# A change to a kernel

A Trainium2 kernel in raw Bass. Each change is traced through the code before it is run; then its result is given, and at the end why.

## The inputs

From the reference program:

~~~python
kernel_name = 'mk_adaln_d1_jaxref_r8_e23f24'
_drawn_inputs = setup_inputs
def setup_inputs(seed: int=0):
    np.random.seed(seed)
    _w = jnp.asarray
    def _L0_attn_setup():
        import jax, jax.numpy as jnp
        import numpy as np
        HIDDEN = 128
        B, S = (8, 256)
        key = jax.random.key(seed)
        k_in, k_w, k_b = jax.random.split(key, 3)
        inputs = jax.random.normal(k_in, (B, S, HIDDEN), dtype=jnp.float32)
        Wq = jax.random.normal(k_w, (HIDDEN, HIDDEN), dtype=jnp.float32) / np.sqrt(HIDDEN)
        bq = jax.random.normal(k_b, (HIDDEN,), dtype=jnp.float32) * 0.01
        return {'inputs': inputs, 'Wq': Wq, 'bq': bq}
    _L0_attn_in = _L0_attn_setup()
    def _L0_ffn_setup():
        import jax, jax.numpy as jnp
        import numpy as np
        B, S, H, FFN, E = (2, 256, 128, 512, 8)
        key = jax.random.key(seed)
        k0, k1, k2, k3 = jax.random.split(key, 4)
        return {'hidden_states': jax.random.normal(k0, (B, S, H), dtype=jnp.float32), 'Wr': jax.random.normal(k1, (H, E), dtype=jnp.float32) * 0.02, 'br': jnp.zeros((E,), dtype=jnp.float32), 'W1': jax.random.normal(k2, (E, H, FFN), dtype=jnp.float32) * 0.02, 'W2': jax.random.normal(k3, (E, FFN, H), dtype=jnp.float32) * 0.02}
    _L0_ffn_in = _L0_ffn_setup()
    _L0_c = _w((lambda *s: np.random.randn(*s).astype(np.float32) * 0.05)(16, 128))
    _L0_wmod = _w((lambda *s: np.random.randn(*s).astype(np.float32) * 0.05)(128, 6 * 128) * 128 ** (-0.5))
    _d = {'L0_attn_inputs': _L0_attn_in['inputs'], 'L0_attn_Wq': _L0_attn_in['Wq'], 'L0_attn_bq': _L0_attn_in['bq'], 'L0_ffn_Wr': _L0_ffn_in['Wr'], 'L0_ffn_br': _L0_ffn_in['br'], 'L0_ffn_W1': _L0_ffn_in['W1'], 'L0_ffn_W2': _L0_ffn_in['W2'], 'L0_c': _L0_c, 'L0_wmod': _L0_wmod}
    _x0 = _d['L0_attn_inputs']
    _d['L0_attn_inputs'] = jax.random.normal(jax.random.fold_in(jax.random.key(seed), 1), (16, 512, 128), dtype=_x0.dtype)
    del _x0
    return _d
def setup_inputs(seed=0):
    import zlib
    import numpy as np
    out = dict(_drawn_inputs(seed))
    spreads = {'L0_ffn_br': (0.0, 0.8)}
    factors = {'L0_attn_bq': 8.0, 'L0_ffn_Wr': 8.0, 'L0_ffn_W1': 7.475, 'L0_ffn_W2': 7.415}
    for name, (base, spread) in spreads.items():
        noise = np.random.default_rng([zlib.crc32(name.encode()), seed]).standard_normal(out[name].shape)
        drawn = base * np.exp(spread * noise) if base else spread * noise
        out[name] = jnp.asarray(drawn.astype(out[name].dtype))
    for name, factor in factors.items():
        out[name] = (out[name] * factor).astype(out[name].dtype)
    return out
~~~

## The kernel

This version passes the check below. Parts that the changes do not touch are left out, as marked.

~~~python
from collections import namedtuple
from contextlib import ExitStack
import concourse.bass as bass
from concourse import mybir
P = 128
F32 = mybir.dt.float32
F32R = mybir.dt.float32r
BF16 = mybir.dt.bfloat16
I32 = mybir.dt.int32
ALU = mybir.AluOpType
ACT = mybir.ActivationFunctionType
AX_X = mybir.AxisListType.X
EPS = 1e-5
PAYLOADS = 5
X_TILES = 6
Batch = namedtuple("Batch", "n p h q r x xr")
def batch_at(n):
    return Batch(n, n % 2, n // 2, n % PAYLOADS, n // PAYLOADS, n % X_TILES, n // X_TILES)
def adaln_block(nc, x_in, Wq, bq, Wr, br, W1, W2, c_in, wmod, out):
    B, S, H = x_in.shape
    E, _, F = W1.shape
    J = S // P
    KF = F // P
    N = B * S
    ROOT = float(H) ** -0.25
    ROW = 3 * H + 4
    ROW_X1, ROW_GATE, ROW_ID, ROW_PROB = H, 2 * H, 3 * H, 3 * H + 1
    TOK = 2 * P
    REGION = N + TOK
    FULL, HALVES = N // TOK, E - 1
    TILES = FULL + HALVES
    RING = 6
    EARLY = 2 * RING
    EARLY_AFTER = B - 6
    assert (EARLY_AFTER * S - E * (TOK - 1) + TOK - 1) // TOK >= EARLY
    REST = FULL - EARLY
    SEGS = 3 * E
    NO_TAIL = (N - E * (TOK - 1) + TOK - 1) // TOK
    assert EARLY + E <= NO_TAIL <= FULL
    assert H == P and J == 4 and F == 512
    rows_dram = nc.dram_tensor("sorted_rows", [E * REGION + TOK, ROW], F32).ap()
    gates_dram = nc.dram_tensor("stored_gates", [B, 2 * H], F32).ap()
    x_view = x_in.rearrange("b (p j) h -> b p (j h)", j=J)
    out_rows = out.rearrange("b s h -> (b s) h")
    with ExitStack() as ctx:
        def sb(name, shape, dt=F32):
            return ctx.enter_context(nc.sbuf_tensor(name, shape, dt))
        def sem(name):
            return ctx.enter_context(nc.semaphore(name))
        scores = [ctx.enter_context(nc.psum_tensor(f"scores{n}", [P, 512], F32)) for n in range(2)]
        flipped = [ctx.enter_context(nc.psum_tensor(f"flipped{n}", [P, 512], F32)) for n in range(2)]
        mixed = [ctx.enter_context(nc.psum_tensor(f"mixed{n}", [P, 512], F32)) for n in range(2)]
        side = [ctx.enter_context(nc.psum_tensor(f"side{n}", [P, 512], F32)) for n in range(2)]
        ident = sb("ident", [P, P])
        upper = sb("upper", [P, P], BF16)
        ones = sb("ones", [P, P], BF16)
# ... lines 57 to 63 left out
        tile_no = sb("tile_no", [1, TILES])
        pad_rows = sb("pad_rows", [P, ROW])
        wq_sb = sb("wq_sb", [P, H])
        bq_sb = sb("bq_sb", [P, 1])
        bq_root = sb("bq_root", [P, 1])
        wr_sb = sb("wr_sb", [P, E])
        br_sb = sb("br_sb", [P, E])
        w1_parts = sb("w1_parts", [P, E, 2, F], F32R)
        up_slot = sb("up_slot", [P, 2, 2, F], F32R)
        down_slot = sb("down_slot", [P, 3, KF, H])
        w2_sb = sb("w2_sb", [P, E * F])
        cond = sb("cond", [B, H])
        cond_e = sb("cond_e", [B, H])
        cond_d = sb("cond_d", [B, H])
        cond_s = sb("cond_s", [B, H])
        silu = sb("silu", [B, H])
        silu_t = sb("silu_t", [P, B])
        wmod_sb = sb("wmod_sb", [P, 6 * H])
        shift1 = sb("shift1", [P, B])
        scale1 = sb("scale1", [P, B])
        shift2 = sb("shift2", [P, B])
        scale2 = sb("scale2", [P, B])
        gate_rows = sb("gate_rows", [B, 2 * H])
        gate_sign = sb("gate_sign", [B, 2 * H])
        gate_neg = sb("gate_neg", [B, 2 * H])
        gate_size = sb("gate_size", [B, 2 * H])
        gate1 = sb("gate1", [P, 2, H])
        x_tile = sb("x_tile", [P, X_TILES, J, H])
        stats1 = sb("stats1", [P, 2, J, 6])
# ... lines 93 to 176 left out
        f_hi = sb("f_hi", [P, 2, TOK], F32R)
        f_lo = sb("f_lo", [P, 2, TOK], F32R)
        hidden = sb("hidden", [P, 2, KF, TOK])
        tokens = sb("tokens", [P, RING, 2], I32)
        gated = sb("gated", [P, 2, 2, H])
        s_consts = sem("s_consts")
        s_pool = sem("s_pool")
        cond_loaded = sem("cond_loaded")
        s_small = sem("s_small")
        s_small2 = sem("s_small2")
        s_dve0 = sem("s_dve0")
        s_cond_e = sem("s_cond_e")
        s_silu = sem("s_silu")
        s_silu_tp = sem("s_silu_tp")
        s_silu_t = sem("s_silu_t")
        s_cols = sem("s_cols")
        s_rowsp = sem("s_rowsp")
        s_mod = sem("s_mod")
        s_mod_dram = sem("s_mod_dram")
        s_pad0 = sem("s_pad0")
        x_loaded = [sem(f"x_loaded{n}") for n in range(X_TILES)]
        gate1_loaded = [sem(f"gate1_loaded{n}") for n in range(2)]
        gate2_loaded = [sem(f"gate2_loaded{n}") for n in range(PAYLOADS)]
        w1_loaded = sem("w1_loaded")
        w2_loaded = sem("w2_loaded")
        w1_split = sem("w1_split")
# ... lines 203 to 271 left out
        def wait(eng, s, value):
            if value > 0:
                eng.wait_ge(s, value)
        def real(b):
            return 0 <= b.n < B
        def attention_slots(slot):
            for k in range(-2, B):
                slot(k)
        def ffn_slots(slot, first):
            for k in range(first, TILES + 1):
                slot(k)
        def real_tile(t):
            return 0 <= t < TILES
        HALF_TILES = range(TILES - 2 * HALVES + 1, TILES, 2)
        def parts(t):
            return 1 if t in HALF_TILES else 2
        def halves_till(t):
            return sum(n < t for n in HALF_TILES)
        def scattered_till(t):
            return sum(16 * parts(n) for n in range(t % RING, t, RING))
        W1_SPLITS = {k: range(k * E // 2, (k + 1) * E // 2) for k in range(2)}
        block = ctx.enter_context(nc.Block())
        @block.sync
        def _(sp):
            def row(b):
                return slice(b.n, b.n + 1)
            def load_x(b):
                if not real(b):
                    return
                wait(sp, x1_ready, J * (b.n - X_TILES + 1))
                sp.dma_start(x_tile[:, b.x:b.x + 1, :, :].rearrange("p b j h -> p b (j h)"),
                             x_view[row(b)].rearrange("b p f -> p b f")
                             ).then_inc(x_loaded[b.x], 16)
            def load_gate1(b):
                if not real(b):
                    return
                wait(sp, v_ready, b.n - 1)
                sp.dma_start(gate1[:, b.p:b.p + 1, :], gates_dram[row(b), 0:H].unsqueeze(0).to_broadcast([P, 1, H])
                             ).then_inc(gate1_loaded[b.p], 16)
            def load_gate2(b):
                if not real(b):
                    return
                wait(sp, scattered[b.q], 16 * J * b.r)
                sp.dma_start(payload[:, b.q, :, ROW_GATE:ROW_GATE + H],
                             gates_dram[row(b), H:2 * H].unsqueeze(1).to_broadcast([P, J, H])
                             ).then_inc(gate2_loaded[b.q], 16)
            load_x(batch_at(0))
            sp.dma_start(wmod_sb[:], wmod).then_inc(s_small2, 16)
            load_x(batch_at(1))
            sp.wait_ge(s_mod, 1)
            sp.dma_start(gates_dram, gate_rows[:]).then_inc(s_mod_dram, 16)
            sp.wait_ge(s_mod_dram, 16)
            def slot(k):
                load_x(batch_at(k + 4))
                load_gate2(batch_at(k))
                load_gate1(batch_at(k + 2))
                if k == -1:
                    sp.dma_start(w1_parts[:, :, 1, :].bitcast(F32), W1.rearrange("e h f -> h e f")
                                 ).then_inc(w1_loaded, 16)
                if k == B - 6:
                    sp.dma_start(w2_sb[:].rearrange("p (e k h) -> p e k h", e=E, k=KF),
                                 W2.rearrange("e (k p) h -> p e k h", p=P)).then_inc(w2_loaded, 16)
            def tile_at(first):
                return rows_dram[bass.ds(first, TOK), :].rearrange("(u p) r -> p u r", p=P)
            def load_early(t):
                wait(sp, y_ready, t - RING + 1)
                first = sp.value_load(early_row[0:1, t:t + 1], min_val=0, max_val=E * REGION)
                sp.dma_start(rows[:, t % RING, :, :], tile_at(first)).then_inc(rows_loaded[t % RING], 16)
            def load(t):
                wait(sp, y_ready, t - RING + 1)
                if parts(t) == 1:
                    n = halves_till(t)
                    first = sp.value_load(half_row[0:1, n:n + 1], min_val=0, max_val=E * REGION)
                    sp.dma_start(rows[:, t % RING, 0, :], rows_dram[bass.ds(first, P), :]
                                 ).then_inc(rows_loaded[t % RING], 16)
                else:
                    n = t - EARLY - halves_till(t)
                    first = sp.value_load(tile_row[0:1, n:n + 1], min_val=0, max_val=E * REGION)
                    sp.dma_start(rows[:, t % RING, :, :], tile_at(first)).then_inc(rows_loaded[t % RING], 16)
            def pad(e):
                first = sp.value_load(tail_row[0:1, e:e + 1], min_val=0, max_val=(E - 1) * REGION + N)
                sp.dma_start(tile_at(first), pad_rows[:].unsqueeze(1).to_broadcast([P, 2, ROW])
                             ).then_inc(tails_filled, 16)
            for k in range(-2, B - 2):
                slot(k)
            sp.wait_ge(s_pad0, 2)
            sp.dma_start(rows_dram[E * REGION:, :].rearrange("(u p) r -> p u r", p=P),
                         pad_rows[:].unsqueeze(1).to_broadcast([P, 2, ROW])).then_inc(tails_filled, 16)
            for k in range(B - 2, B):
                slot(k)
# ... lines 362 to 374 left out
            for t in range(EARLY, TILES):
                if t == NO_TAIL:
                    sp.wait_ge(tails_filled, 16 * (E + 1))
                if t == HALF_TILES[0]:
                    sp.wait_ge(half_plan_ready, 1)
                load(t)
                if t - EARLY < E:
                    pad(t - EARLY)
            for k in range(TILES, TILES + RING):
                sp.wait_ge(y_scattered[k % RING], scattered_till(k))
        @block.tensor
        def _(pe):
            pe.wait_ge(s_silu, 1)
            pe.wait_ge(s_consts, 1)
            nc.tensor.transpose(side[0][:, 0:B], silu[:], ident[0:B, 0:B]).then_inc(s_silu_tp, 1)
            pe.wait_ge(s_silu_t, 1)
            pe.wait_ge(s_small2, 16)
            for n, part in enumerate((0, 1, 3, 4)):
                last = nc.tensor.matmul(mixed[0][:, n * B:(n + 1) * B], wmod_sb[:, part * H:(part + 1) * H],
                                        silu_t[:], start=True, stop=True)
            last.then_inc(s_cols, 1)
            def flip_xn(b):
                if not real(b):
                    return
                wait(pe, xn_ready, b.n)
                wait(pe, v_ready, b.n)
                for j in range(J):
                    if b.n == 0:
                        pe.wait_ge((xn0_act, xn0_dve)[j // 2], j % 2 + 1)
                    last = nc.tensor.transpose(side[1][:, j * P:(j + 1) * P], xn[:, j, :], ident[:])
                last.then_inc(xn_flipped, 1)
                if b.n == 0:
                    gate_products()
            def gate_products():
                for n, part in enumerate((2, 5)):
                    last = nc.tensor.matmul(mixed[1][0:B, n * H:(n + 1) * H], silu_t[:],
                                            wmod_sb[:, part * H:(part + 1) * H], start=True, stop=True)
                last.then_inc(s_rowsp, 1)
            def project(b):
                if not real(b):
                    return
                pe.wait_ge(h_ready, b.n + 1)
                if b.n == 0:
                    pe.wait_ge(s_small, 64)
                nc.tensor.matmul(side[1][:], wq_sb[:], h_t[:], start=True, stop=True).then_inc(q_projected, 1)
            def flip_v(b):
                if not real(b):
                    return
                pe.wait_ge(q_ready, b.n + 1)
                pe.wait_ge(q_hi_ready, b.n + 1)
                for j in range(J):
                    last = nc.tensor.transpose(side[1][:, j * P:(j + 1) * P],
                                               q_t[:, b.p, j * P:(j + 1) * P], ident[:])
                last.then_inc(v_flipped, 1)
            def score(b, j):
                if not real(b):
                    return
                if j == 0:
                    pe.wait_ge(q_split, b.n + 1)
                wait(pe, exp_done, J * b.n + j - 1)
                mine = slice(j * P, (j + 1) * P)
                o = scores[j % 2][:]
                nc.tensor.matmul(o, q_lo[:, b.p, mine], q_hi[:, b.p, :], start=True, stop=False)
                nc.tensor.matmul(o, q_hi[:, b.p, mine], q_lo[:, b.p, :], start=False, stop=False)
                nc.tensor.matmul(o, q_hi[:, b.p, mine], q_hi[:, b.p, :], start=False, stop=True
                                 ).then_inc(scores_ready, 1)
            def flip_probs(b, j):
                if not real(b):
                    return
                pe.wait_ge(exp_done, J * b.n + j + 1)
                wait(pe, probs_t_ready, J * b.n + j - 1)
                for k in range(J):
                    last = nc.tensor.transpose(flipped[j % 2][:, k * P:(k + 1) * P],
                                               probs[:, j % 2, k * P:(k + 1) * P], ident[:])
                last.then_inc(probs_flipped, 1)
            def mix(b, j):
                if not real(b):
                    return
                pe.wait_ge(probs_t_ready, J * b.n + j + 1)
                if j == 0:
                    pe.wait_ge(v_ready, b.n + 1)
                wait(pe, x1_ready, J * b.n + j - 1)
                for k in range(J):
                    last = nc.tensor.matmul(mixed[j % 2][:, 0:H], probs_t[:, j % 2, k * P:(k + 1) * P],
                                            v_sb[:, b.p, k, :], start=(k == 0), stop=(k == J - 1))
                last.then_inc(attn_done, 1)
            def flip_xn2(b):
                if not real(b):
                    return
                pe.wait_ge(xn2_ready, b.n + 1)
                if b.n > 0:
                    pe.wait_ge(place_link, 3 * (b.n - 1) + 1)
                for j in range(J):
                    last = nc.tensor.transpose(side[0][:, j * P:(j + 1) * P], xn2[:, j, :], ident[:])
                last.then_inc(xn2_flipped, 1)
            def router(b):
                if not real(b):
                    return
                pe.wait_ge(h2t_ready, b.n + 1)
                for j in range(J):
                    last = nc.tensor.matmul(side[0][:, j * E:(j + 1) * E], h2_t[:, j * P:(j + 1) * P],
                                            wr_sb[:], start=True, stop=True)
                last.then_inc(logits_ready, 1)
            def flip_h2(b):
                if not real(b):
                    return
                pe.wait_ge(logit_ready, b.n + 1)
                for j in range(J):
                    last = nc.tensor.transpose(side[0][:, j * P:(j + 1) * P], h2_t[:, j * P:(j + 1) * P],
                                               ident[:])
                last.then_inc(h2_flipped, 1)
            def places(b):
# ... lines 487 to 491 left out
                if b.n == EARLY_AFTER:
                    nc.tensor.matmul(side[0][:, J * E:J * E + E], ones[:], seen[:], start=True, stop=True)
                o = side[0][:, 0:J * E].rearrange("p (j e) -> p j e", e=E)
                nc.tensor.matmul(o, upper[:], mask[:], start=True, stop=False)
                nc.tensor.matmul(o, ones[:], seen[:].unsqueeze(1).to_broadcast([P, J, E]),
                                 start=False, stop=False)
                for d in range(1, J):
                    last = nc.tensor.matmul(o[:, d:J, :], ones[:], mask[:, 0:J - d, :],
                                            start=False, stop=(d == J - 1))
                last.then_inc(places_ready, 1)
            def flip_rows(t):
                if not real_tile(t):
                    return
                pe.wait_ge(rows_loaded[t % RING], 16 * (t // RING + 1))
                if t == 0:
                    pe.wait_ge(v_ready, B)
                wait(pe, f_split, t)
                for u in range(parts(t)):
                    last = nc.tensor.transpose(side[1][:, u * P:(u + 1) * P], rows[:, t % RING, u, 0:H], ident[:])
                last.then_inc(f_flipped, 1)
            def up(t):
# ... lines 513 to 523 left out
                for f in range(KF):
                    bank = (scores, flipped)[t % 2][f // chunks]
                    o = bank[:, (f % chunks) * width:(f % chunks + 1) * width]
                    hi = up_slot[:, t % 2, 0, f * P:(f + 1) * P]
                    lo = up_slot[:, t % 2, 1, f * P:(f + 1) * P]
                    nc.tensor.matmul(o, hi, f_lo[:, t % 2, 0:width], start=True, stop=False)
                    nc.tensor.matmul(o, lo, f_hi[:, t % 2, 0:width], start=False, stop=False)
                    last = nc.tensor.matmul(o, hi, f_hi[:, t % 2, 0:width], start=False, stop=True)
                    if f % chunks == chunks - 1:
                        last.then_inc(up_done, chunks // 2)
            def down(t):
# ... lines 535 to 541 left out
                for u in range(parts(t)):
                    for f in range(KF):
                        last = nc.tensor.matmul(mixed[t % 2][:, u * H:(u + 1) * H],
                                                hidden[:, t % 2, f, u * P:(u + 1) * P],
                                                down_slot[:, t % 3, f, :], start=(f == 0), stop=(f == KF - 1))
                last.then_inc(down_done, 1)
            def slot(k):
                before2, before, now, after, after2 = (batch_at(k + d) for d in range(-2, 3))
                ending = k == B - 1
                score(now, 1)
                flip_probs(now, 0)
                mix(before, 3)
                project(after)
                if ending:
                    flip_rows(0)
                score(now, 2)
                router(before2)
                flip_probs(now, 1)
                mix(now, 0)
                score(now, 3)
                flip_v(after)
                flip_h2(before2)
                if ending:
                    flip_rows(1)
                flip_probs(now, 2)
                mix(now, 1)
                score(after, 0)
                flip_probs(now, 3)
                places(before2)
                if ending:
                    up(0)
                mix(now, 2)
                flip_xn(after2)
                flip_xn2(before)
            attention_slots(slot)
            def ffn_slot(k):
                flip_rows(k + 2)
                up(k + 1)
                down(k)
# ... lines 581 to 595 left out
            up(3)
            places(last_one)
            flip_rows(4)
            down(3)
            pe.wait_ge(seen_ready, B + 1)
            nc.tensor.matmul(side[0][:, 0:E], ones[:], seen[:], start=True, stop=True).then_inc(counts_ready, 1)
            flip_rows(5)
            up(4)
            ffn_slots(ffn_slot, 4)
        @block.scalar
        def _(act):
            act.dma_start(cond[:], c_in).then_inc(cond_loaded, 16)
            act.wait_ge(cond_loaded, 16)
            nc.scalar.activation(cond_e[:], cond[:], ACT.Exp, scale=-1.0).then_inc(s_cond_e, 1)
            act.dma_start(wq_sb[:], Wq).then_inc(s_small, 16)
            act.dma_start(bq_sb[:], bq.rearrange("(p a) -> p a", a=1)).then_inc(s_small, 16)
            act.dma_start(wr_sb[:], Wr).then_inc(s_small, 16)
            act.dma_start(br_sb[:], br.rearrange("(a e) -> a e", a=1).to_broadcast([P, E])).then_inc(s_small, 16)
            def normalize1(b):
                if not real(b):
                    return
                act.wait_ge(offset1_ready, b.n + 1)
                act.wait_ge(x_loaded[b.x], 16 * (b.xr + 1))
                wait(act, xn_flipped, b.n)
                for j in range(J // 2 if b.n == 0 else J):
                    last = nc.scalar.activation(xn[:, j, :], x_tile[:, b.x, j, :], ACT.Identity,
                                                bias=offset1[:, b.p, j:j + 1], scale=rstd1[:, b.p, j:j + 1])
                    if b.n == 0:
                        last.then_inc(xn0_act, 1)
                if b.n > 0:
                    last.then_inc(xn_ready, 1)
            def input_t(b):
                if not real(b):
                    return
                act.wait_ge(xn_flipped, b.n + 1)
                if b.n == 0:
                    act.wait_ge(s_dve0, 6)
                wait(act, q_projected, b.n)
                col = slice(b.n, b.n + 1)
                nc.scalar.activation(h_t[:], side[1][:], ACT.Identity, bias=shift1[:, col],
                                     scale=scale1[:, col]).then_inc(h_ready, 1)
            def query(b):
                if not real(b):
                    return
                act.wait_ge(q_projected, b.n + 1)
                if b.n == 0:
                    act.wait_ge(s_small, 64)
                wait(act, q_split, b.n - 1)
                wait(act, v_ready, b.n - 1)
                nc.scalar.activation(q_t[:, b.p, :], side[1][:], ACT.Identity, bias=bq_sb[:, 0:1]
                                     ).then_inc(q_ready, 1)
                if b.n == 0:
                    act.wait_ge(bias_ready, 1)
                nc.scalar.activation(q_hi[:, b.p, :], side[1][:], ACT.Identity, bias=bq_root[:, 0:1], scale=ROOT
                                     ).then_inc(q_hi_ready, 1)
            def exps(b, j):
                if not real(b):
                    return
                act.wait_ge(max_found, J * b.n + j + 1)
                wait(act, probs_flipped, J * b.n + j - 1)
                wait(act, x1_ready, J * (b.n - 2) + j + 1)
                c = b.p * J + j
                nc.scalar.activation(probs[:, j % 2, :], scores[j % 2][:], ACT.Exp, bias=row_max[:, c:c + 1],
                                     accum_out=den[:, c:c + 1]).then_inc(exp_done, 1)
            def copy_probs(b, j):
                if not real(b):
                    return
                act.wait_ge(probs_flipped, J * b.n + j + 1)
                wait(act, attn_done, J * b.n + j - 1)
                nc.scalar.activation(probs_t[:, j % 2, :], flipped[j % 2][:], ACT.Copy).then_inc(probs_t_ready, 1)
            def router_input(b):
                if not real(b):
                    return
                act.wait_ge(xn2_flipped, b.n + 1)
                wait(act, h2_flipped, b.n)
                col = slice(b.n, b.n + 1)
                nc.scalar.activation(h2_t[:], side[0][:], ACT.Identity, bias=shift2[:, col],
                                     scale=scale2[:, col]).then_inc(h2t_ready, 1)
            def ffn_input(b):
                if not real(b):
                    return
                act.wait_ge(h2_flipped, b.n + 1)
                wait(act, scattered[b.q], 16 * J * b.r)
                nc.scalar.activation(payload[:, b.q, :, 0:H], side[0][:].rearrange("p (j h) -> p j h", j=J),
                                     ACT.Copy).then_inc(h2_ready, 1)
            def logit_exp(b):
                if not real(b):
                    return
                act.wait_ge(logit_ready, b.n + 1)
                nc.scalar.activation(logit_e[:], logit[:], ACT.Exp, scale=-1.0).then_inc(logit_e_ready, 1)
            def split_w1_hi(e):
                act.wait_ge(w1_loaded, 16)
                nc.scalar.activation(w1_parts[:, e, 0, :], w1_parts[:, e, 1, :].bitcast(F32), ACT.Copy).then_inc(w1_half, 1)
            def split_hi(t):
                if not real_tile(t):
                    return
                act.wait_ge(f_flipped, t + 1)
                wait(act, up_done, 2 * (t - 1))
                nc.scalar.activation(f_hi[:, t % 2, 0:P * parts(t)], side[1][:, 0:P * parts(t)], ACT.Copy).then_inc(f_hi_ready, 1)
            def gelu(t):
                if not real_tile(t):
                    return
                if parts(t) == 1:
                    act.wait_ge(up_done, 2 * t + 2)
                    act.wait_ge(down_done, t - 1)
                    nc.scalar.activation(hidden[:, t % 2, :, 0:P], (scores, flipped)[t % 2][0][:].rearrange(
                        "p (f t) -> p f t", f=KF), ACT.Gelu).then_inc(gelu_done, 2)
                    return
                for half in range(2):
# ... lines 705 to 707 left out
                    nc.scalar.activation(hidden[:, t % 2, 2 * half:2 * half + 2, :].rearrange("p f t -> p (f t)"),
                                         (scores, flipped)[t % 2][half][:], ACT.Gelu).then_inc(gelu_done, 1)
            def slot(k):
                before2, before, now, after, after2 = (batch_at(k + d) for d in range(-2, 3))
                ending = k == B - 1
                exps(now, 1)
                copy_probs(now, 0)
                query(after)
                if ending:
                    split_hi(0)
                exps(now, 2)
                copy_probs(now, 1)
                logit_exp(before2)
                exps(now, 3)
                ffn_input(before2)
                if ending:
                    split_hi(1)
                copy_probs(now, 2)
                normalize1(after2)
                exps(after, 0)
                copy_probs(now, 3)
                if ending:
                    gelu(0)
                input_t(after2)
                router_input(before)
                for e in W1_SPLITS.get(k, ()):
                    split_w1_hi(e)
            attention_slots(slot)
            def ffn_slot(k):
                split_hi(k + 2)
                gelu(k + 1)
# ... lines 739 to 752 left out
        def _(dve):
            def ln1(b):
                if not real(b):
                    return
                wait(dve, x_loaded[b.x], 16 * (b.xr + 1))
                for j in range(J):
                    nc.vector.bn_stats(stats1[:, b.p, j, :], x_tile[:, b.x, j, :]).then_inc(ln1_stats, 1)
                for j in range(J):
                    wait(dve, ln1_stats, J * b.n + j + 1)
                    nc.vector.bn_aggr(moments1[:, b.p, j, :], stats1[:, b.p, j, :]).then_inc(ln1_moments, 1)
            def variance1(b):
                if not real(b):
                    return
                dve.wait_ge(ln1_moments, J * b.n + J)
                nc.vector.tensor_scalar_mul(neg_mean1[:, b.p, :], moments1[:, b.p, :, 0], -1.0)
                nc.vector.tensor_scalar_add(var1[:, b.p, :], moments1[:, b.p, :, 1], EPS).then_inc(var1_ready, 1)
            dve.wait_ge(s_cond_e, 1)
            nc.vector.tensor_scalar_add(cond_d[:], cond_e[:], 1.0).then_inc(s_dve0, 1)
            dve.wait_ge(s_dve0, 1)
            nc.vector.reciprocal(cond_s[:], cond_d[:]).then_inc(s_dve0, 1)
            dve.wait_ge(s_dve0, 2)
            nc.vector.tensor_tensor(silu[:], cond[:], cond_s[:], ALU.mult).then_inc(s_silu, 1)
            ln1(batch_at(0))
            variance1(batch_at(0))
            dve.wait_ge(s_silu_tp, 1)
            nc.vector.tensor_copy(silu_t[:], side[0][:, 0:B]).then_inc(s_silu_t, 1)
            ln1(batch_at(1))
            dve.wait_ge(offset1_ready, 1)
            for j in range(J // 2, J):
                nc.vector.tensor_scalar(xn[:, j, :], x_tile[:, 0, j, :], rstd1[:, 0, j:j + 1], offset1[:, 0, j:j + 1],
                                        ALU.mult, ALU.add).then_inc(xn0_dve, 1)
            variance1(batch_at(1))
            dve.wait_ge(s_cols, 1)
            nc.vector.tensor_copy(shift1[:], mixed[0][:, 0:B]).then_inc(s_dve0, 1)
            nc.vector.tensor_scalar_add(scale1[:], mixed[0][:, B:2 * B], 1.0).then_inc(s_dve0, 1)
            nc.vector.tensor_copy(shift2[:], mixed[0][:, 2 * B:3 * B]).then_inc(s_dve0, 1)
            nc.vector.tensor_scalar_add(scale2[:], mixed[0][:, 3 * B:4 * B], 1.0).then_inc(s_dve0, 1)
            dve.wait_ge(s_rowsp, 1)
# ... lines 791 to 795 left out
            dve.wait_ge(s_dve0, 9)
            nc.vector.scalar_tensor_tensor(gate_rows[:], gate_sign[:], -1.0, gate_size[:], ALU.add, ALU.mult
                                           ).then_inc(s_mod, 1)
            dve.wait_ge(s_consts, 5)
            nc.vector.tensor_copy(region[:], region_i[:])
# ... lines 801 to 803 left out
            dve.wait_ge(s_small, 64)
            nc.vector.tensor_scalar_mul(bq_root[:], bq_sb[:], ROOT).then_inc(bias_ready, 1)
            def split_q(b):
                if not real(b):
                    return
                dve.wait_ge(q_hi_ready, b.n + 1)
                nc.vector.scalar_tensor_tensor(q_lo[:, b.p, :], q_t[:, b.p, :], ROOT, q_hi[:, b.p, :].bitcast(F32),
                                               ALU.mult, ALU.subtract).then_inc(q_split, 1)
            def values(b):
                if not real(b):
                    return
                dve.wait_ge(v_flipped, b.n + 1)
                dve.wait_ge(gate1_loaded[b.p], 16 * (b.h + 1))
                nc.vector.tensor_tensor(v_sb[:, b.p, :, :], side[1][:].rearrange("p (j h) -> p j h", j=J),
                                        gate1[:, b.p, :].unsqueeze(1).to_broadcast([P, J, H]), ALU.mult
                                        ).then_inc(v_ready, 1)
            def find_max(b, j):
                if not real(b):
                    return
                dve.wait_ge(scores_ready, J * b.n + j + 1)
                c = b.p * J + j
                nc.vector.tensor_reduce(row_max[:, c:c + 1], scores[j % 2][:], AX_X, ALU.max, negate=True
                                        ).then_inc(max_found, 1)
            def invert_den(b, pair):
                if not real(b):
                    return
                dve.wait_ge(exp_done, J * b.n + 2 * pair + 2)
                c = b.p * J + 2 * pair
                nc.vector.reciprocal(den_inv[:, c:c + 2], den[:, c:c + 2]).then_inc(den_ready, 1)
            def residual(b, j):
                if not real(b):
                    return
                if j == 0:
                    wait(dve, scattered[b.q], 16 * J * b.r)
                dve.wait_ge(den_ready, 2 * b.n + j // 2 + 1)
                dve.wait_ge(attn_done, J * b.n + j + 1)
                c = b.p * J + j
                nc.vector.scalar_tensor_tensor(payload[:, b.q, j, ROW_X1:ROW_X1 + H], mixed[j % 2][:, 0:H], den_inv[:, c:c + 1],
                                               x_tile[:, b.x, j, :], ALU.mult, ALU.add).then_inc(x1_ready, 1)
            def ln2_stats_of(b, j):
                if not real(b):
                    return
                wait(dve, x1_ready, J * b.n + j + 1)
                nc.vector.bn_stats(stats2[:, b.p, j, :], payload[:, b.q, j, ROW_X1:ROW_X1 + H]).then_inc(ln2_stats, 1)
            def ln2_moments_of(b, j):
                if not real(b):
                    return
                wait(dve, ln2_stats, J * b.n + j + 1)
                nc.vector.bn_aggr(moments2[:, b.p, j, :], stats2[:, b.p, j, :]).then_inc(ln2_moments, 1)
                if j == J - 1:
                    dve.wait_ge(ln2_moments, J * b.n + J)
                    nc.vector.tensor_scalar_add(var2[:, b.p, :], moments2[:, b.p, :, 1], EPS).then_inc(var2_ready, 1)
            def normalize2(b, js):
                if not real(b):
                    return
                dve.wait_ge(rstd2_ready, b.n + 1)
                wait(dve, xn2_flipped, b.n)
                for j in js:
                    last = nc.vector.tensor_scalar(xn2[:, j, :], payload[:, b.q, j, ROW_X1:ROW_X1 + H], moments2[:, b.p, j, 0:1],
                                                   rstd2[:, b.p, j:j + 1], ALU.subtract, ALU.mult)
                if js[-1] == J - 1:
                    last.then_inc(xn2_ready, 1)
            def add_bias(b):
                if not real(b):
                    return
                dve.wait_ge(logits_ready, b.n + 1)
                nc.vector.tensor_tensor(logit[:].rearrange("p (j e) -> p j e", e=E),
                                        side[0][:, 0:J * E].rearrange("p (j e) -> p j e", e=E),
                                        br_sb[:].unsqueeze(1).to_broadcast([P, J, E]), ALU.add
                                        ).then_inc(logit_ready, 1)
            def wide(a):
                return a.unsqueeze(2).to_broadcast([P, J, E])
            def choose(b, part):
                if not real(b):
                    return
                at_expert = logit_d[:].rearrange("p (j e) -> p j e", e=E)
                if part == 0:
                    dve.wait_ge(logit_e_ready, b.n + 1)
                    nc.vector.tensor_scalar_add(logit_d[:], logit_e[:], 1.0).then_inc(route_link, 1)
                else:
                    dve.wait_ge(route_link, 5 * b.n + part)
                if part == 1:
# ... lines 886 to 891 left out
                if part == 3:
                    nc.vector.tensor_tensor(ranked[:], at_max[:], order[:].unsqueeze(1).to_broadcast([P, J, E]),
                                            ALU.mult).then_inc(route_link, 1)
                if part == 4:
# ... lines 896 to 899 left out
            def choose_slots(b, part):
                if not real(b):
                    return
                if part == 0:
                    dve.wait_ge(places_ready, b.n + 1)
                    if b.n == EARLY_AFTER:
                        nc.vector.tensor_copy(early_i[:], side[0][0:1, J * E:J * E + E]).then_inc(early_counted, 1)
                    nc.vector.tensor_tensor(place[:], side[0][:, 0:J * E].rearrange("p (j e) -> p j e", e=E),
                                            region[:, 0:E].unsqueeze(1).to_broadcast([P, J, E]), ALU.add
# ... lines 909 to 922 left out
            def load_offset(t):
                if t in offsets or not real_tile(t):
                    return
                n = halves_till(t)
                if t < EARLY:
                    mine = early_weights[0:1, t:t + 1]
                elif parts(t) == 1:
                    mine = half_weights[0:1, n:n + 1]
                else:
                    mine = tile_weights[0:1, t - EARLY - n:t - EARLY - n + 1]
                offsets[t] = dve.value_load(mine, min_val=0, max_val=(E - 1) * F)
# ... lines 934 to 951 left out
            def split_lo(t):
                if not real_tile(t):
                    return
                dve.wait_ge(f_hi_ready, t + 1)
                nc.vector.tensor_sub(f_lo[:, t % 2, 0:P * parts(t)], side[1][:, 0:P * parts(t)],
                                     f_hi[:, t % 2, 0:P * parts(t)].bitcast(F32)
                                     ).then_inc(f_split, 1)
# ... lines 959 to 975 left out
            def early_step_of(ins):
                linked[0] += 1
                ins.then_inc(early_link, 1)
                dve.wait_ge(early_link, linked[0])
# ... lines 980 to 1019 left out
            def slot(k):
                before2, before, now, after, after2 = (batch_at(k + d) for d in range(-2, 3))
                planning = k == EARLY_AFTER + 3
                ending = k == B - 1
                find_max(now, 1)
                residual(before, 2)
                ln2_stats_of(before, 2)
                if k >= 0:
                    ln1(after2)
                ln2_moments_of(before, 2)
                if k >= 0:
                    variance1(after2)
                if planning:
                    early_plan(0)
                if ending:
                    dve.wait_ge(early_ready, 1)
                    dve.wait_ge(w1_split, E)
                    dve.wait_ge(w2_loaded, 16)
                    fill_slots(0)
                find_max(now, 2)
                if ending:
                    split_lo(0)
                residual(before, 3)
                add_bias(before2)
                ln2_stats_of(before, 3)
                ln2_moments_of(before, 3)
                split_q(after)
                if planning:
                    early_plan(1)
                find_max(now, 3)
                choose(before2, 0)
                invert_den(now, 0)
                choose(before2, 1)
                residual(now, 0)
                choose(before2, 2)
                ln2_stats_of(now, 0)
                choose(before2, 3)
                values(after)
                choose(before2, 4)
                ln2_moments_of(now, 0)
                choose(before2, 5)
                if planning:
                    early_plan(2)
                if k == EARLY_AFTER + 4:
                    early_plan(3)
                if ending:
                    split_lo(1)
                normalize2(before, (0, 1))
                find_max(after, 0)
                normalize2(before, (2, 3))
                choose_slots(before2, 0)
                residual(now, 1)
                invert_den(now, 1)
                ln2_stats_of(now, 1)
                ln2_moments_of(now, 1)
                choose_slots(before2, 1)
                choose_slots(before2, 2)
            attention_slots(slot)
            done = [0]
            def step(ins):
                done[0] += 1
                ins.then_inc(plan_link, 1)
                dve.wait_ge(plan_link, done[0])
# ... lines 1083 to 1152 left out
            def ffn_slot(k):
                fill_slots(k + 2)
                split_lo(k + 2)
                finish(k - 1)
# ... lines 1157 to 1194 left out
        def _(pool):
            nc.gpsimd.memset(ident[:], 0.0).then_inc(s_pool, 1)
            nc.gpsimd.memset(upper[:], 1.0).then_inc(s_pool, 1)
            nc.gpsimd.memset(ones[:], 1.0)
# ... lines 1199 to 1213 left out
            def invert1(b):
                if not real(b):
                    return
                pool.wait_ge(var1_ready, b.n + 1)
                nc.gpsimd.tensor_tensor(rstd1[:, b.p, :], var1[:, b.p, :], neg_half[:], ALU.pow
                                        ).then_inc(rstd1_ready, 1)
                pool.wait_ge(rstd1_ready, b.n + 1)
                nc.gpsimd.tensor_tensor(offset1[:, b.p, :], neg_mean1[:, b.p, :], rstd1[:, b.p, :], ALU.mult
                                        ).then_inc(offset1_ready, 1)
            def invert2(b):
                if not real(b):
                    return
                pool.wait_ge(var2_ready, b.n + 1)
                nc.gpsimd.tensor_tensor(rstd2[:, b.p, :], var2[:, b.p, :], neg_half[:], ALU.pow
                                        ).then_inc(rstd2_ready, 1)
            def token_ids(b):
                if not real(b):
                    return
                wait(pool, scattered[b.q], 16 * J * b.r)
                nc.gpsimd.tensor_copy(payload[:, b.q, :, ROW_ID].bitcast(I32), token_id[:, b.n * J:(b.n + 1) * J]
                                      ).then_inc(ids_ready, 1)
# ... lines 1235 to 1247 left out
            def split_w1_lo(e):
                pool.wait_ge(w1_half, e + 1)
                nc.gpsimd.tensor_sub(w1_parts[:, e, 1, :], w1_parts[:, e, 1, :].bitcast(F32),
                                     w1_parts[:, e, 0, :].bitcast(F32)
                                     ).then_inc(w1_split, 1)
            def slot(k):
                before2, before, after2 = batch_at(k - 2), batch_at(k - 1), batch_at(k + 2)
                invert1(after2)
                invert2(before)
                token_ids(before2)
                for e in W1_SPLITS.get(k, ()):
                    split_w1_lo(e)
                scatter(before2)
            attention_slots(slot)
            def write_out(t):
                if not real_tile(t):
                    return
                wait(pool, y_ready, t + 1)
                for u in range(parts(t)):
                    nc.gpsimd.indirect_dma_start(
                        out_rows, bass.IndirectOffsetOnAxis(ap=tokens[:, t % RING, u:u + 1], axis=0),
                        y_out[:, t % RING, u, :], None, bounds_check=N - 1, oob_is_err=False
                    ).then_inc(y_scattered[t % RING], 16)
            def ffn_slot(k):
                write_out(k - 1)
# ... lines 1273 to 1279 left out
_INS = ["L0_attn_inputs", "L0_attn_Wq", "L0_attn_bq", "L0_ffn_Wr", "L0_ffn_br", "L0_ffn_W1", "L0_ffn_W2", "L0_c",
        "L0_wmod"]
def kernel(**inputs):
# ... lines 1283 to 1288 left out
    for name in _INS:
        a = _np.ascontiguousarray(inputs[name])
        arrays[f"in_{name}_dram"] = a
        args.append(nc.dram_tensor(f"in_{name}_dram", a.shape, _mybir.dt.from_np(a.dtype), kind="ExternalInput").ap())
    shape = arrays["in_L0_attn_inputs_dram"].shape
    args.append(nc.dram_tensor("out_0_dram", shape, _mybir.dt.float32, kind="ExternalOutput").ap())
# ... lines 1295 to 1298 left out
~~~

## The check

Each version is built for the chip and then run in the instruction-level simulator with its race detector on. The run must end, and the outputs must be finite and agree with the reference within bounds. A version can fail by a data race, a semaphore race, a deadlock, NaN or inf, wrong values, a read of memory that it has not written, or a refusal by the build. The simulator fills memory that was never written with NaN and refuses most reads of bytes that still belong to an earlier tile. The race detector takes semaphore waits and drains, with what follows from them, as order. Queue order serves between TensorE's matmuls and transposes, except in the row-tile case below; on another engine it does not order a compute instruction's write after an earlier compute instruction's read, whatever the distance. It also counts as data races, when nothing orders them, two engines on one PSUM bank and 32-partition quadrant, reads included; two matmuls from different row tiles of one tiling mode into one bank and quadrant; and two Pool instructions in which different Q7 cores both read or both write the same 16 partitions, the cores being counted from each operand's start partition. A wait on an engine's compute instruction covers its earlier compute instructions. Most reads of SBUF or PSUM bytes last written under another tensor's name are refused, padding included.

## Change 1, to the kernel above

~~~diff
--- before.py
+++ after.py
@@ -73,10 +73,9 @@
         down_slot = sb("down_slot", [P, 3, KF, H])
         w2_sb = sb("w2_sb", [P, E * F])
         cond = sb("cond", [B, H])
-        cond_e = sb("cond_e", [B, H])
-        cond_d = sb("cond_d", [B, H])
-        cond_s = sb("cond_s", [B, H])
-        silu = sb("silu", [B, H])
+        cond_e = sb("cond_e", [P, B])
+        cond_d = sb("cond_d", [P, B])
+        cond_s = sb("cond_s", [P, B])
         silu_t = sb("silu_t", [P, B])
         wmod_sb = sb("wmod_sb", [P, 6 * H])
         shift1 = sb("shift1", [P, B])
@@ -186,8 +185,9 @@
         s_small2 = sem("s_small2")
         s_dve0 = sem("s_dve0")
         s_cond_e = sem("s_cond_e")
-        s_silu = sem("s_silu")
-        s_silu_tp = sem("s_silu_tp")
+        cond_flipped = sem("cond_flipped")
+        gate0_spread = sem("gate0_spread")
+        gate0_kept = sem("gate0_kept")
         s_silu_t = sem("s_silu_t")
         s_cols = sem("s_cols")
         s_rowsp = sem("s_rowsp")
@@ -303,7 +303,7 @@
                              x_view[row(b)].rearrange("b p f -> p b f")
                              ).then_inc(x_loaded[b.x], 16)
             def load_gate1(b):
-                if not real(b):
+                if not real(b) or b.n == 0:
                     return
                 wait(sp, v_ready, b.n - 1)
                 sp.dma_start(gate1[:, b.p:b.p + 1, :], gates_dram[row(b), 0:H].unsqueeze(0).to_broadcast([P, 1, H])
@@ -384,9 +384,9 @@
                 sp.wait_ge(y_scattered[k % RING], scattered_till(k))
         @block.tensor
         def _(pe):
-            pe.wait_ge(s_silu, 1)
+            pe.wait_ge(cond_loaded, 16)
             pe.wait_ge(s_consts, 1)
-            nc.tensor.transpose(side[0][:, 0:B], silu[:], ident[0:B, 0:B]).then_inc(s_silu_tp, 1)
+            nc.tensor.transpose(side[0][:, 0:B], cond[:], ident[0:B, 0:B]).then_inc(cond_flipped, 1)
             pe.wait_ge(s_silu_t, 1)
             pe.wait_ge(s_small2, 16)
             for n, part in enumerate((0, 1, 3, 4)):
@@ -420,6 +420,10 @@
             def flip_v(b):
                 if not real(b):
                     return
+                if b.n == 0:
+                    pe.wait_ge(s_mod, 1)
+                    nc.tensor.matmul(flipped[1][:, 0:H], ident[0:B, 0:1].to_broadcast([B, P]), gate_rows[:, 0:H],
+                                     start=True, stop=True).then_inc(gate0_spread, 1)
                 pe.wait_ge(q_ready, b.n + 1)
                 pe.wait_ge(q_hi_ready, b.n + 1)
                 for j in range(J):
@@ -605,8 +609,8 @@
         @block.scalar
         def _(act):
             act.dma_start(cond[:], c_in).then_inc(cond_loaded, 16)
-            act.wait_ge(cond_loaded, 16)
-            nc.scalar.activation(cond_e[:], cond[:], ACT.Exp, scale=-1.0).then_inc(s_cond_e, 1)
+            act.wait_ge(cond_flipped, 1)
+            nc.scalar.activation(cond_e[:], side[0][:, 0:B], ACT.Exp, scale=-1.0).then_inc(s_cond_e, 1)
             act.dma_start(wq_sb[:], Wq).then_inc(s_small, 16)
             act.dma_start(bq_sb[:], bq.rearrange("(p a) -> p a", a=1)).then_inc(s_small, 16)
             act.dma_start(wr_sb[:], Wr).then_inc(s_small, 16)
@@ -648,6 +652,9 @@
                     act.wait_ge(bias_ready, 1)
                 nc.scalar.activation(q_hi[:, b.p, :], side[1][:], ACT.Identity, bias=bq_root[:, 0:1], scale=ROOT
                                      ).then_inc(q_hi_ready, 1)
+                if b.n == 0:
+                    act.wait_ge(gate0_spread, 1)
+                    nc.scalar.activation(gate1[:, 0, :], flipped[1][:, 0:H], ACT.Copy).then_inc(gate0_kept, 1)
             def exps(b, j):
                 if not real(b):
                     return
@@ -771,11 +778,9 @@
             dve.wait_ge(s_dve0, 1)
             nc.vector.reciprocal(cond_s[:], cond_d[:]).then_inc(s_dve0, 1)
             dve.wait_ge(s_dve0, 2)
-            nc.vector.tensor_tensor(silu[:], cond[:], cond_s[:], ALU.mult).then_inc(s_silu, 1)
+            nc.vector.tensor_tensor(silu_t[:], side[0][:, 0:B], cond_s[:], ALU.mult).then_inc(s_silu_t, 1)
             ln1(batch_at(0))
             variance1(batch_at(0))
-            dve.wait_ge(s_silu_tp, 1)
-            nc.vector.tensor_copy(silu_t[:], side[0][:, 0:B]).then_inc(s_silu_t, 1)
             ln1(batch_at(1))
             dve.wait_ge(offset1_ready, 1)
             for j in range(J // 2, J):
@@ -813,7 +818,10 @@
                 if not real(b):
                     return
                 dve.wait_ge(v_flipped, b.n + 1)
-                dve.wait_ge(gate1_loaded[b.p], 16 * (b.h + 1))
+                if b.n == 0:
+                    dve.wait_ge(gate0_kept, 1)
+                else:
+                    dve.wait_ge(gate1_loaded[b.p], 16 * (b.h + b.p))
                 nc.vector.tensor_tensor(v_sb[:, b.p, :, :], side[1][:].rearrange("p (j h) -> p j h", j=J),
                                         gate1[:, b.p, :].unsqueeze(1).to_broadcast([P, J, H]), ALU.mult
                                         ).then_inc(v_ready, 1)
~~~

### Trace

1. Hunks in order.
 a. Buffers: `cond_e`, `cond_d`, `cond_s` go from [B,H] to [P,B]; `silu` goes away.
 b. Semaphores: `s_silu` and `s_silu_tp` go; `cond_flipped`, `gate0_spread`, `gate0_kept` come.
 c. `load_gate1` skips batch 0.
 d. PE transposes `cond` instead of `silu` into `side[0][:, 0:B]`, after `cond_loaded` 16.
 e. `flip_v(0)` gains a wait on `s_mod` and a matmul into `flipped[1][:, 0:H]`.
 f. ACT prologue: Exp reads `side[0][:, 0:B]` after `cond_flipped`.
 g. `query(0)` gains a wait on `gate0_spread` and a copy `flipped[1]` to `gate1[:, 0, :]`.
 h. DVE prologue: the product goes straight into `silu_t`; the PSUM copy and its wait go.
 i. `values` waits on `gate0_kept` for batch 0, otherwise on `gate1_loaded[b.p]` at `16 * (b.h + b.p)`.

2. Shapes (a, d, f, h). B = 16, H = P = 128. `cond` is [16,128], `ident[0:B, 0:B]` is [16,16], so the transpose gives [128,16] in `side[0]`. Exp writes `cond_e` [128,16], the add and reciprocal keep [128,16], and the product of `side[0][:, 0:B]` with `cond_s` fills `silu_t` [128,16]. The product is c * 1/(1+exp(-c)), the same silu in transposed form. It has one PSUM input and one SBUF input, inside the limit the Trainium skill's PSUM page gives for VectorE (one tensor input from PSUM). ScalarE may read fp32 PSUM. Space shrinks.

3. Does anything read `side[0]` before it is written, or do two engines meet on its bank? PE waits `cond_loaded` 16 (the full count of the ACT-issued DMA) and `s_consts` 1 (the wait that already covered `ident[0:B, 0:B]`), then `.then_inc(cond_flipped, 1)`. ACT waits for it, reads, and raises `s_cond_e`. DVE waits `s_cond_e` 1, does the add (`s_dve0` 1), the reciprocal (2), waits 2, then reads `side[0]`. So the ACT read ends before the DVE read starts. PE then waits `s_silu_t` 1 before any further matmul, and its next write to `side[0]` is `flip_xn2(0)`, much later. The chain PE, ACT, DVE, PE is closed by semaphores at every link.

4. Removed waits. `dve.wait_ge(s_silu_tp, 1)` ordered a DVE read after the PE transpose; `s_cond_e` now implies that. ACT's `cond_loaded` wait moved to PE, the only printed reader of `cond`. `s_dve0` still counts 1, 2, then 3 to 6 for the column copies, so `act.wait_ge(s_dve0, 6)` and `dve.wait_ge(s_dve0, 9)` keep their meaning; the removed product never incremented it. Lines 791 to 795 are left out but the diff does not touch them.

5. Does the start deadlock? ACT issues the cond DMA before waiting on `cond_flipped`. PE needs that DMA and the Pool constants. The printed Pool start is memsets; lines 1199 to 1213 are left out. No printed Pool line before them depends on ACT. DVE needs `s_cond_e`. The `s_small` DMAs follow Exp on ACT as before. No printed cycle exists.

6. The spread matmul's value. `ident[0:B, 0:1].to_broadcast([B, P])` is stationary [K=16, M=128], entry [k,p] = ident[k,0], which is 1 for k=0 and 0 otherwise. Moving `gate_rows[:, 0:H]` is [16,128]. Out[p,h] = gate_rows[0,h]: batch 0's gate on every partition, exactly what the skipped DMA delivered from `gates_dram[0:1, 0:H]`. Columns 0:H are part 2, the attention gate. Both operands are fp32 SBUF starting at partition 0, output 512 bytes per partition in one bank. The zero step lies in the free dimension, while dim 0 steps one row, as the SBUF page requires. All 16 gate rows are written by `scalar_tensor_tensor(gate_rows[:] ...)`, so zero times NaN does not arise.

7. Is `gate_rows` ready, and can `pe.wait_ge(s_mod, 1)` hang? `s_mod` follows `s_rowsp`, raised by `gate_products()` inside `flip_xn(0)` in PE slot k=-2. `flip_v(0)` comes in slot k=-1. Between them PE needs only `h_ready` 1 and `s_small` 64 in `project(0)`. DVE's path to `s_mod` needs `offset1_ready`, `s_cols`, `s_rowsp`, all produced before `flip_v(0)`; its own `s_small` wait stands after `s_mod`. No cycle.

8. Can `query(0)` and `flip_v(0)` block each other? ACT raises `q_ready` and `q_hi_ready` before waiting on `gate0_spread`. PE issues the spread matmul before waiting on `q_ready`. ACT's earlier `bias_ready` wait is met by the DVE prologue. Then DVE `values(0)` waits `v_flipped` 1 and `gate0_kept` 1, both reachable. The first `exps(0, 0)` follows on ACT and needs `find_max(0, 0)`, which DVE runs after `values(0)`; ACT has already delivered `gate0_kept` by then.

9. Who next writes `flipped[1]`? `flip_probs(0, 1)` at k=0. Its `wait(pe, probs_t_ready, 0 + 1 - 1)` is value 0, so it is skipped; is the ACT copy out of `flipped[1]` then unprotected? The other wait is `exp_done` ≥ 2. That is raised by `exps(0, 1)`, issued on ACT after `query(0)`'s copy. The check states that a wait on an engine's compute instruction covers its earlier compute instructions, and ScalarE is a strict FIFO. The copy is covered. `flip_probs(0, 0)` uses `flipped[0]`, another bank. Between the spread and the copy, PE's transposes go to `side[1]`, and no DVE line uses `flipped`. The spread matmul's 16 contraction rows differ from the later transposes' 128, but `gate0_spread`, the copy and `exp_done` order the pair anyway.

10. `side[1]` in the same stretch: ACT reads it for `q_t` and `q_hi`; PE overwrites it only after `q_hi_ready` 1. The extra copy reads another bank. Unchanged.

11. `gate1` slot 0. Writer ACT (batch 0), then reader `values(0)`, then DMA for batch 2, issued after `wait(sp, v_ready, 1)`. `v_ready` 1 follows `gate0_kept`, so both the read and the ACT write precede the DMA.

12. Counts of `gate1_loaded`. Slot 0 receives batches 2, 4, ..., 14: batch 2 wants 16*(1+0)=16, batch 4 wants 32, batch 14 wants 112, equal to 7 DMAs. Slot 1: batch 1 wants 16*(0+1)=16, batch 3 wants 32, batch 15 wants 16*(7+1)=128, 8 DMAs. Each load waits for the values pass two batches earlier, so no two DMAs on one semaphore overlap.

13. Did the skipped DMA order anything else? It ran after `s_mod_dram` 16 on SP; later gate loads still follow that wait in program order, and `gate_rows` has no printed later writer. Batch 1's gate load still has its own completion count.

14. Weighing. No fault is found. The riskiest new access is the ACT read of `flipped[1]` against `flip_probs(0, 1)`, closed by `pe.wait_ge(exp_done, J * b.n + j + 1)`. The residual doubt is the builder's acceptance of a stationary operand with zero step, and the left-out lines. The forecast is a pass.

Verdict before the run: it passes the check (chance of passing: 91 in 100).

### Result

The version passed the check. It also gave the right result on a Trainium2 chip.

## Why change 1 passed

A near version was refused by the build:

~~~text
AssertionError: tensor_tensor: in0 and in1 cannot both be in PSUM; an instruction reads at most one non-scalar input from PSUM (copy one to SBUF first)
  line 1083, in _: attention_slots(slot)
  line 278, in attention_slots: slot(k)
  line 1063, in slot: values(after)
  line 823, in values: nc.vector.tensor_tensor(v_sb[:, b.p, :, :], side[1][:].rearrange("p (j h) -> p j h", j=J),
~~~

From that version to this one:

~~~diff
--- before.py
+++ after.py
@@ -188,4 +188,5 @@
         cond_flipped = sem("cond_flipped")
         gate0_spread = sem("gate0_spread")
+        gate0_kept = sem("gate0_kept")
         s_silu_t = sem("s_silu_t")
         s_cols = sem("s_cols")
@@ -652,4 +653,7 @@
                 nc.scalar.activation(q_hi[:, b.p, :], side[1][:], ACT.Identity, bias=bq_root[:, 0:1], scale=ROOT
                                      ).then_inc(q_hi_ready, 1)
+                if b.n == 0:
+                    act.wait_ge(gate0_spread, 1)
+                    nc.scalar.activation(gate1[:, 0, :], flipped[1][:, 0:H], ACT.Copy).then_inc(gate0_kept, 1)
             def exps(b, j):
                 if not real(b):
@@ -816,11 +820,9 @@
                 dve.wait_ge(v_flipped, b.n + 1)
                 if b.n == 0:
-                    dve.wait_ge(gate0_spread, 1)
-                    gate = flipped[1][:, 0:H]
+                    dve.wait_ge(gate0_kept, 1)
                 else:
-                    dve.wait_ge(gate1_loaded[b.p], 16 * ((b.n - 1) // 2 + 1))
-                    gate = gate1[:, b.p, :]
+                    dve.wait_ge(gate1_loaded[b.p], 16 * (b.h + b.p))
                 nc.vector.tensor_tensor(v_sb[:, b.p, :, :], side[1][:].rearrange("p (j h) -> p j h", j=J),
-                                        gate.unsqueeze(1).to_broadcast([P, J, H]), ALU.mult
+                                        gate1[:, b.p, :].unsqueeze(1).to_broadcast([P, J, H]), ALU.mult
                                         ).then_inc(v_ready, 1)
             def find_max(b, j):
~~~

The product in `values(0)` is the tightest place. Its first input is `side[1]`, in PSUM, and the new gate for batch 0 is made by a matmul, so it too starts in PSUM, in `flipped[1][:, 0:H]`. The near version set `gate = flipped[1][:, 0:H]` and gave both to one `tensor_tensor`; the build refused it with "in0 and in1 cannot both be in PSUM", raised from `values(after)`. The rule stands in the message and in the Trainium skill's PSUM page, which says that with two PSUM tensor inputs the second is read as zeros and no error is reported.

In this version ACT first runs `nc.scalar.activation(gate1[:, 0, :], flipped[1][:, 0:H], ACT.Copy).then_inc(gate0_kept, 1)`. DVE waits on `gate0_kept` 1 and reads `gate1[:, b.p, :]`, in SBUF, so only `side[1]` is in PSUM.

The copy brings its own orders. It waits on `gate0_spread` 1, after the matmul. The next printed writer of `flipped[1]`, `flip_probs(0, 1)`, waits on `exp_done` 2, raised by a later ACT instruction. The batch 2 load into gate slot 0 waits on `v_ready` 1, after DVE's read. The changed wait, `16 * (b.h + b.p)`, gives 16 for batches 1 and 2, the first loads of their slots.

The trace in hindsight. The forecast was right. Steps 8, 9, 11 and 12 carried most of it: the ACT copy, its order before `flip_probs(0, 1)`, the reuse of gate slot 0, and the counts 16 to 112 and 16 to 128, which recount correctly. Step 2 applied the limit of one PSUM tensor input to the silu product only; no step applied it to `values(0)`, the reason the ACT copy exists, though step 8 named its wait. Steps 4 and 5 rested partly on left-out lines. The result settles step 14's doubt: the build accepted the zero-step stationary operand, and the chip gave the right result.

To carry over. When a change replaces a DMA load of an SBUF operand by a matmul result, check every VectorE instruction that reads it for a second PSUM input, then check that the copy to SBUF is ordered before the next writer of both the bank and the SBUF slot.
